# Mean of valid item embeddings per user, projected to item logits

A Trainium2 kernel in raw Bass, and a series of changes to it. Each change is traced through the code, then its result is given.

Users are handled in eight tiles of 128. For each tile DVE sorts the ids into a list of 40, Pool gathers 36 table rows per user as nine chunks of four into four `rows` buffers zeroed by ACT, and DVE adds them; a branch with further gathers serves users with more than 36 valid ids. PE transposes each mean, ACT and DVE split means and weights into high and low float32r parts, and PE sums three products per slice in PSUM for each block of 500 items, with tiles joining the block loop at `JOIN`. DVE adds the bias while it moves banks to `stage`, and SP loads weights and stores results. Counting semaphores order every handover between engines, while the order of calls in each engine's program decides which waits can be met.

## The reference

~~~python
import numpy as np
import jax
import jax.numpy as jnp
def _softmax(x, axis=-1):
    return jax.nn.softmax(x, axis=axis)
def _gelu(x):
    return jax.nn.gelu(x, approximate=True)
def _silu(x):
    return jax.nn.silu(x)
def _sigmoid(x):
    return jax.nn.sigmoid(x)
def _layernorm(x, axis=-1, eps=1e-05):
    m = jnp.mean(x, axis=axis, keepdims=True)
    v = jnp.var(x, axis=axis, keepdims=True)
    return (x - m) / jnp.sqrt(v + eps)
def _scatter_add(tgt, idx, src, axis=0):
    return tgt.at[idx].add(src)
def _segment_sum(src, seg, n):
    return jax.ops.segment_sum(src, seg, n)
kernel_name = 'mk_rec_standalone_d1_rec_r8_a6f00c'
def setup_inputs(seed: int=0):
    np.random.seed(seed)
    _w = jnp.asarray
    def _rec_inputs():
        import jax
        import jax.numpy as jnp
        _rk = jax.random.key(seed)
        r_sequence_ids = jax.random.randint(jax.random.fold_in(_rk, 1), (1024, 200), 35, 109962, jnp.int32)
        return r_sequence_ids
    r_sequence_ids = _rec_inputs()
    def _L0_rec_setup():
        import jax, jax.numpy as jnp
        import numpy as np
        N_ITEMS = 12500
        HIDDEN = 512
        BATCH = 64
        SEQ = 200
        key = jax.random.key(seed)
        k1, k2, k3 = jax.random.split(key, 3)
        sequence_ids = jax.random.randint(k1, (BATCH, SEQ), 0, 13750, dtype=jnp.int64 if jax.config.jax_enable_x64 else jnp.int32)
        emb_table = jax.random.normal(k2, (N_ITEMS, HIDDEN), dtype=jnp.float32) * 0.02
        proj_w = jax.random.normal(k3, (HIDDEN, N_ITEMS), dtype=jnp.float32) * 0.02
        proj_b = jnp.zeros((N_ITEMS,), dtype=jnp.float32)
        return {'sequence_ids': sequence_ids, 'emb_table': emb_table, 'proj_w': proj_w, 'proj_b': proj_b}
    _L0_rec_all = _L0_rec_setup()
    _L0_rec_in = {k: v for k, v in _L0_rec_all.items() if k in ('emb_table', 'proj_w', 'proj_b')}
    del _L0_rec_all
    return {'r_sequence_ids': r_sequence_ids, 'L0_rec_emb_table': _L0_rec_in['emb_table'], 'L0_rec_proj_w': _L0_rec_in['proj_w'], 'L0_rec_proj_b': _L0_rec_in['proj_b']}
def reference(r_sequence_ids, L0_rec_emb_table, L0_rec_proj_w, L0_rec_proj_b):
    import jax
    import jax.numpy as jnp
    def _L0_rec_ref(sequence_ids, emb_table, proj_w, proj_b):
        import jax, jax.numpy as jnp
        import numpy as np
        N_ITEMS = 12500
        HIDDEN = 512
        BATCH = 64
        SEQ = 200
        valid = sequence_ids < emb_table.shape[0]
        safe_ids = jnp.where(valid, sequence_ids, 0)
        seq_emb = emb_table[safe_ids]
        seq_emb = seq_emb * valid[..., None].astype(seq_emb.dtype)
        denom = jnp.maximum(valid.sum(axis=1, keepdims=True).astype(seq_emb.dtype), 1.0)
        user_repr = seq_emb.sum(axis=1) / denom
        logits = user_repr @ proj_w + proj_b
        return logits
    y = _L0_rec_ref(r_sequence_ids, L0_rec_emb_table, L0_rec_proj_w, L0_rec_proj_b)
    return y
_drawn_inputs = setup_inputs
def setup_inputs(seed=0):
    import zlib
    import numpy as np
    out = dict(_drawn_inputs(seed))
    spreads = {'L0_rec_proj_b': (0.0, 0.1)}
    factors = {'L0_rec_emb_table': 2.918, 'L0_rec_proj_w': 2.914}
    for name, (base, spread) in spreads.items():
        noise = np.random.default_rng([zlib.crc32(name.encode()), seed]).standard_normal(out[name].shape)
        drawn = base * np.exp(spread * noise) if base else spread * noise
        out[name] = jnp.asarray(drawn.astype(out[name].dtype))
    for name, factor in factors.items():
        out[name] = (out[name] * factor).astype(out[name].dtype)
    return out
~~~

## The kernel

This version passes the check below.

~~~python
import concourse.bass as bass
from concourse import mybir
from contextlib import ExitStack
def mean_embedding_projection(nc, ids, table, proj, bias, out, FAST=36,
                              JOIN=(0, 5, 10, 15, 20, 24, 29, 33)):
    F32, F32R, BF16 = mybir.dt.float32, mybir.dt.float32r, mybir.dt.bfloat16
    I32, U32 = mybir.dt.int32, mybir.dt.uint32
    ALU, ACT, AX = mybir.AluOpType, mybir.ActivationFunctionType, mybir.AxisListType
    P = 128
    USERS, SEQ = ids.shape
    ITEMS, HID = table.shape
    TILES = USERS // P
    K = HID // P
    TOP = 8
    BW = 500
    NB = ITEMS // BW
    CH = 4
    BACK = 2
    TURNS = TOP // BACK
    LISTED = -(-FAST // TOP) * TOP
    PARTS = FAST // CH
    CHUNKS = PARTS * TILES
    SORT_AT = (2, 3, 4, 5, 6)
    BLOCKS = JOIN[-1] + NB
    RAW, SPLIT, BIAS, STAGE, ROWS, LISTS = 2, 4, 3, 2, 4, 2
    POOL_TILES = 4
    BANKS = 6
    LEAD_W = 5
    LEAD_BIAS = 2
    PART_AT = (0, 32, 64)
    BIAS_ROWS = PART_AT[-1] + NB
    LEAD_LOW = SPLIT - 1
    HIGH_AFTER, LOW_AFTER, BIAS_AFTER = (5, 7), (4, 6), (2, 3)
    MORE = -(-(SEQ - FAST) // TOP)
    AGAIN = LISTED - FAST
    KEY_OPS = 4
    SORT_OPS = KEY_OPS + 2 * (LISTED // TOP)
    assert NB <= PART_AT[1] and BIAS_ROWS <= P
    assert len(SORT_AT) == LISTED // TOP and CH == 4 and PARTS >= 3 and NB * BW == ITEMS and PARTS * CH == FAST and TOP % CH == 0 and PARTS * POOL_TILES % ROWS == 0
    assert len(JOIN) == TILES and JOIN[0] == 0 and TILES % POOL_TILES == 0 and POOL_TILES % LISTS == 0
    def tiles(q):
        here = [t for t in range(TILES) if JOIN[t] <= q < JOIN[t] + NB]
        return here[0], len(here)
    def after_block(q):
        return sum(tiles(x)[1] for x in range(q + 1))
    most_tiles = max(tiles(q)[1] for q in range(BLOCKS))
    def due(q):
        def step(c):
            t, j = divmod(c, PARTS)
            return max(0, JOIN[t - 1] - 2 - (j + 1) * (JOIN[t - 1] - JOIN[t]) // PARTS)
        return [c for c in range(PARTS, CHUNKS) if step(c) == q]
    assert sorted(sum(map(due, range(BLOCKS)), [])) == list(range(PARTS, CHUNKS))
    def gathered(c):
        return CH * (c // ROWS + 1)
    w_view = proj.rearrange("(k p) n -> p k n", p=P)
    out_view = out.rearrange("(m p) n -> p m n", p=P)
    ids_view = ids.rearrange("(m p) s -> p m s", p=P)
    bias_view = bias.rearrange("(b n) -> b n", n=BW)
    ctx = ExitStack()
    with ctx:
        def sb(name, shape, dt):
            return ctx.enter_context(nc.sbuf_tensor(name, shape, dt))
        def sem(name):
            return ctx.enter_context(nc.semaphore(name))
        ids_sb = sb("ids_sb", [P, TILES, SEQ], I32)
        shift = sb("shift", [P, SEQ], F32)
        key = sb("key", [P, SEQ], F32)
        top = sb("top", [P, LISTED], F32)
        index = sb("index", [P, LISTS, LISTED], U32)
        count = sb("count", [P, TILES], F32)
        count1 = sb("count1", [P, TILES], F32)
        inv_count = sb("inv_count", [P, TILES], F32)
        limit = sb("limit", [P, MORE], I32)
        over = sb("over", [P, TILES, MORE], F32)
        ones = sb("ones", [P, 1], F32)
        zero = sb("zero", [P, 1], F32)
        hit = sb("hit", [1, TILES, MORE], F32)
        rounds_f = sb("rounds_f", [1, 2 * TILES], F32)
        need = sb("need", [1, 2 * TILES], I32)
        rows = sb("rows", [P, ROWS, CH, HID], F32)
        sums = sb("sums", [P, CH, HID], F32)
        total = sb("total", [P, HID], F32)
        mean = sb("mean", [P, HID], F32)
        ident = sb("ident", [P, P], F32)
        mean_hi = sb("mean_hi", [P, TILES, K * P], F32R)
        mean_lo = sb("mean_lo", [P, TILES, K * P], F32R)
        fb_key = sb("fb_key", [P, SEQ + AGAIN], F32)
        fb_top = sb("fb_top", [P, TOP], F32)
        fb_index = sb("fb_index", [P, TOP], U32)
        fb_rows = sb("fb_rows", [P, BACK + 1, HID], F32)
        w_raw = sb("w_raw", [P, RAW, K, BW], F32)
        w_hi = sb("w_hi", [P, SPLIT, K, BW], F32R)
        w_lo = sb("w_lo", [P, SPLIT, K, BW], F32R)
        bias_raw = sb("bias_raw", [BIAS_ROWS, BW], F32)
        bias_parts = sb("bias_parts", [BIAS_ROWS, BW], BF16)
        pick = sb("pick", [BIAS_ROWS, NB], BF16)
        bias_sb = sb("bias_sb", [P, BIAS, BW], F32)
        stage = sb("stage", [P, STAGE, most_tiles, BW], F32)
        valid = stage[:, 0].rearrange("p m n -> p (m n)")[:, 0:TILES * SEQ].rearrange("p (t s) -> p t s", t=TILES)
        acc = ctx.enter_context(nc.psum_tensor("acc", [P, BANKS, 512], F32))
        turned = ctx.enter_context(nc.psum_tensor("turned", [P, K * P], F32))
        overs = turned[0:1]
        spread = ctx.enter_context(nc.psum_tensor("spread", [P, 512], F32))
        s_ids0 = sem("first_ids_loaded")
        s_ids = sem("ids_loaded")
        s_const = sem("constants_set")
        s_ident = sem("identity_built")
        s_sort = sem("sort_steps")
        s_index = sem("index_ready")
        s_count = sem("count_steps")
        s_overs = sem("overs_summed")
        s_need = sem("needs_ready")
        s_zeroed = sem("chunks_zeroed")
        s_rows = [sem(f"rows_gathered{i}") for i in range(ROWS)]
        s_summed = sem("chunks_summed")
        s_folded = sem("sums_folded")
        s_mean = sem("means_ready")
        s_turned = sem("means_turned")
        s_mean_hi = sem("mean_hi_ready")
        s_mean_lo = sem("mean_lo_ready")
        s_fb = [sem(f"branch_steps{t}") for t in range(TILES)]
        s_fb_go = sem("branch_index_ready")
        s_fb_rows = sem("branch_rows_gathered")
        s_pool_passed = sem("pool_passed")
        s_dve_passed = sem("dve_passed")
        s_raw = [sem(f"w_loaded{i}") for i in range(RAW)]
        s_bias_zero = sem("bias_rows_zeroed")
        s_bias_raw = sem("bias_loaded")
        s_bias_hi = sem("bias_high_ready")
        s_bias_parts = sem("bias_split_steps")
        s_pick = sem("pick_steps")
        s_spread = sem("bias_spread")
        s_bias = sem("bias_ready")
        s_w_hi = sem("w_hi_ready")
        s_w_lo = sem("w_lo_ready")
        s_product = sem("products_done")
        s_moved = sem("banks_freed")
        s_stored = [sem(f"stored{i}") for i in range(STAGE)]
        block = ctx.enter_context(nc.Block())
        def further(engine, t):
            return (engine.value_load(need[0:1, bass.ds(t + TILES, 1)], min_val=0, max_val=MORE),
                    engine.value_load(need[0:1, bass.ds(t, 1)], min_val=0, max_val=MORE * TILES))
        @block.sync
        def _(sp):
            def load_w(q):
                if q >= RAW:
                    sp.wait_ge(s_w_lo, q - RAW + 1)
                sp.dma_start(w_raw[:, q % RAW], w_view[:, :, bass.ts(q % NB, BW)]).then_inc(s_raw[q % RAW], 16)
            sp.dma_start(ids_sb[:, 0], ids_view[:, 0]).then_inc(s_ids0, 16)
            sp.dma_start(ids_sb[:, 1:], ids_view[:, 1:]).then_inc(s_ids, 16)
            sp.wait_ge(s_bias_zero, 1)
            for at in PART_AT:
                sp.dma_start(bias_raw[at:at + NB], bias_view).then_inc(s_bias_raw, 16)
            for q in range(LEAD_W):
                load_w(q)
            for q in range(BLOCKS):
                if q + LEAD_W < BLOCKS:
                    load_w(q + LEAD_W)
                first, n = tiles(q)
                sp.wait_ge(s_moved, BANKS + after_block(q))
                sp.dma_start(out_view[:, first:first + n, bass.ts(q % NB, BW)],
                             stage[:, q % STAGE, 0:n]).then_inc(s_stored[q % STAGE], 16)
            for i in range(STAGE):
                sp.wait_ge(s_stored[i], 16 * len(range(i, BLOCKS, STAGE)))
        @block.gpsimd
        def _(pool):
            def alone():
                pool.sem_inc(s_pool_passed, 1)
            pool.memset(ident[:], 0.0).then_inc(s_ident, 1)
            pool.wait_ge(s_ident, 1)
            pool.affine_select(out=ident[:], in_=ident[:], compare_op=ALU.not_equal, fill=1.0, base=0,
                               pattern=[[-1, P]], channel_multiplier=1).then_inc(s_ident, 1)
            pool.iota(limit[:], pattern=[[TOP, MORE]], base=FAST, channel_multiplier=0).then_inc(s_ident, 1)
            def gather(dst, column):
                return pool.indirect_dma_start(
                    out=dst, out_offset=None, in_=table,
                    in_offset=bass.IndirectOffsetOnAxis(ap=column, axis=0),
                    bounds_check=ITEMS - 1, oob_is_err=False)
            with pool.Fori(0, TILES // POOL_TILES) as i:
                for tt in range(POOL_TILES):
                    t = POOL_TILES * i + tt
                    for j in range(PARTS):
                        buf = (PARTS * tt + j) % ROWS
                        if CH * j % TOP == 0:
                            pool.wait_ge(s_index, LISTED // TOP * t + (CH * j // TOP + 1))
                        pool.wait_ge(s_zeroed, PARTS * t + (j + 1))
                        alone()
                        for c in range(CH):
                            gather(rows[:, buf, c, :], index[:, tt % LISTS, CH * j + c:CH * j + c + 1]).then_inc(
                                s_rows[buf], 16)
                    pool.wait_ge(s_need, 1)
                    rounds, rounds_before = further(pool, t)
                    with pool.If(rounds > 0):
                        with pool.Fori(0, rounds) as r:
                            for turn in range(TURNS):
                                pool.wait_ge(s_fb_go, TURNS * (rounds_before + r) + (turn + 1))
                                alone()
                                for c in range(BACK):
                                    gather(fb_rows[:, c, :], fb_index[:, BACK * turn + c:BACK * turn + c + 1]).then_inc(
                                        s_fb_rows, 16)
        @block.scalar
        def _(act):
            def clear(c):
                if c >= ROWS:
                    act.wait_ge(s_summed, c - ROWS + 1)
                nc.scalar.activation(rows[:, c % ROWS].rearrange("p c d -> p (c d)"),
                                     zero[:, 0:1].to_broadcast([P, CH * HID]), ACT.Copy).then_inc(s_zeroed, 1)
            def w_high(q):
                if q >= SPLIT:
                    act.wait_ge(s_product, after_block(q - SPLIT))
                act.wait_ge(s_raw[q % RAW], 16 * (q // RAW + 1))
                nc.scalar.activation(w_hi[:, q % SPLIT], w_raw[:, q % RAW], ACT.Copy).then_inc(s_w_hi, 1)
            def mean_high(t):
                act.wait_ge(s_turned, t + 1)
                nc.scalar.activation(mean_hi[:, t], turned[:], ACT.Copy).then_inc(s_mean_hi, 1)
            def bias_copy(q):
                act.wait_ge(s_spread, q + 1)
                if q >= BIAS:
                    act.wait_ge(s_moved, BANKS + after_block(q - BIAS))
                nc.scalar.activation(bias_sb[:, q % BIAS], spread[:, 0:BW], ACT.Copy).then_inc(s_bias, 1)
            act.wait_ge(s_const, 1)
            for c in range(ROWS):
                clear(c)
            act.wait_ge(s_bias_raw, 16 * len(PART_AT))
            nc.scalar.activation(bias_parts[:], bias_raw[:], ACT.Copy).then_inc(s_bias_hi, 1)
            for q in range(RAW):
                w_high(q)
            for c in range(PARTS):
                clear(c + ROWS)
                if c in BIAS_AFTER:
                    bias_copy(BIAS_AFTER.index(c))
                if c in HIGH_AFTER:
                    w_high(RAW + HIGH_AFTER.index(c))
            mean_high(0)
            for q in range(BLOCKS):
                if q + LEAD_BIAS < BLOCKS:
                    bias_copy(q + LEAD_BIAS)
                for c in due(q):
                    if c + ROWS < CHUNKS:
                        clear(c + ROWS)
                if q + SPLIT < BLOCKS:
                    w_high(q + SPLIT)
                if q + 2 in JOIN:
                    mean_high(JOIN.index(q + 2))
        @block.vector
        def _(dve):
            def alone():
                dve.sem_inc(s_dve_passed, 1)
            def keys(dst, t, step, at):
                dve.tensor_scalar(shift[:], ids_sb[:, t], 0.0, float(ITEMS), ALU.is_lt, ALU.mult).then_inc(step, 1)
                dve.wait_ge(step, at + 1)
                dve.tensor_tensor(dst, shift[:], ids_sb[:, t], ALU.add).then_inc(step, 1)
                dve.wait_ge(step, at + 2)
                dve.tensor_scalar(dst, dst, 0.0, -1.0, ALU.max, ALU.mult).then_inc(step, 1)
                dve.wait_ge(step, at + 3)
                dve.tensor_scalar(dst, dst, float(ITEMS), 0.0, ALU.add, ALU.max).then_inc(step, 1)
                dve.wait_ge(step, at + 4)
            def sort(t, rounds=range(LISTED // TOP)):
                at = SORT_OPS * t
                if 0 in rounds:
                    keys(key[:], t, s_sort, at)
                for r in rounds:
                    eight = top[:, TOP * r:TOP * (r + 1)]
                    dve.max(eight, key[:]).then_inc(s_sort, 1)
                    dve.wait_ge(s_sort, at + KEY_OPS + 2 * r + 1)
                    dve.tensor_scalar(index[:, t % LISTS, TOP * r:TOP * (r + 1)], eight, -1.0, float(ITEMS),
                                      ALU.mult, ALU.add).then_inc(s_index, 1)
                    dve.match_replace(key[:], eight, key[:], -1.0).then_inc(s_sort, 1)
                    dve.wait_ge(s_sort, at + KEY_OPS + 2 * r + 2)
            def add_chunk(c):
                t, j = divmod(c, PARTS)
                if j == 0:
                    return
                if j == 1:
                    dve.wait_ge(s_rows[(c - 1) % ROWS], 16 * gathered(c - 1))
                else:
                    dve.wait_ge(s_summed, c)
                dve.wait_ge(s_rows[c % ROWS], 16 * gathered(c))
                dve.tensor_tensor(sums[:], rows[:, (c - 1) % ROWS] if j == 1 else sums[:], rows[:, c % ROWS],
                                  ALU.add).then_inc(s_summed, 2 if j == 1 else 1)
                if j == PARTS - 1:
                    half = CH // 2
                    dve.wait_ge(s_summed, c + 1)
                    dve.tensor_tensor(sums[:, 0:half], sums[:, 0:half], sums[:, half:], ALU.add).then_inc(s_folded, 1)
                    dve.wait_ge(s_folded, 2 * t + 1)
                    dve.tensor_tensor(total[:], sums[:, 0], sums[:, 1], ALU.add).then_inc(s_folded, 1)
            def mean_of(t):
                dve.wait_ge(s_folded, 2 * (t + 1))
                rounds, rounds_before = further(dve, t)
                with dve.If(rounds > 0):
                    keys(fb_key[:, 0:SEQ], t, s_fb[t], 0)
                    at = KEY_OPS
                    for r in range(LISTED // TOP):
                        dve.max(fb_top[:], fb_key[:, 0:SEQ]).then_inc(s_fb[t], 1)
                        dve.wait_ge(s_fb[t], at + 2 * r + 1)
                        dve.match_replace(fb_key[:, 0:SEQ], fb_top[:], fb_key[:, 0:SEQ], -1.0).then_inc(s_fb[t], 1)
                        dve.wait_ge(s_fb[t], at + 2 * r + 2)
                    at += 2 * (LISTED // TOP) + 1
                    dve.tensor_copy(fb_key[:, SEQ:], fb_top[:, TOP - AGAIN:]).then_inc(s_fb[t], 1)
                    dve.wait_ge(s_fb[t], at)
                    per_round = 2 * TURNS + 2
                    with dve.Fori(0, rounds) as r:
                        step = per_round * r + at
                        dve.max(fb_top[:], fb_key[:]).then_inc(s_fb[t], 1)
                        dve.wait_ge(s_fb[t], step + 1)
                        alone()
                        dve.match_replace(fb_key[:], fb_top[:], fb_key[:], -1.0).then_inc(s_fb[t], 1)
                        dve.tensor_scalar(fb_index[:], fb_top[:], -1.0, float(ITEMS), ALU.mult, ALU.add)
                        for turn in range(TURNS):
                            dve.memset(fb_rows[:, 0:BACK, :], 0.0).then_inc(s_fb_go, 1)
                            done = TURNS * (rounds_before + r) + (turn + 1)
                            dve.wait_ge(s_fb_rows, 16 * BACK * done)
                            dve.tensor_reduce(fb_rows[:, BACK, :],
                                              fb_rows[:, 0:BACK, :].rearrange("p c d -> p d c"),
                                              AX.X, ALU.add).then_inc(s_fb[t], 1)
                            dve.wait_ge(s_fb[t], step + (2 + 2 * turn + 1))
                            dve.tensor_tensor(total[:], total[:], fb_rows[:, BACK, :], ALU.add).then_inc(s_fb[t], 1)
                            dve.wait_ge(s_fb[t], step + (2 + 2 * turn + 2))
                            alone()
                dve.tensor_scalar(mean[:], total[:], inv_count[:, t:t + 1], None, ALU.mult).then_inc(s_mean, 1)
            def mean_low(t):
                dve.wait_ge(s_mean_hi, t + 1)
                dve.tensor_tensor(mean_lo[:, t], turned[:], mean_hi[:, t].bitcast(F32), ALU.subtract).then_inc(
                    s_mean_lo, 1)
            def w_low(q):
                dve.wait_ge(s_w_hi, q + 1)
                dve.tensor_tensor(w_lo[:, q % SPLIT], w_raw[:, q % RAW], w_hi[:, q % SPLIT].bitcast(F32),
                                  ALU.subtract).then_inc(s_w_lo, 1)
            def move_out(q):
                first, n = tiles(q)
                dve.wait_ge(s_bias, q + 1)
                if q >= STAGE:
                    dve.wait_ge(s_stored[q % STAGE], 16 * (q // STAGE))
                for r in range(after_block(q) - n, after_block(q)):
                    m = r - (after_block(q) - n)
                    dve.wait_ge(s_product, r + 1)
                    dve.tensor_tensor(stage[:, q % STAGE, m], acc[:, r % BANKS, 0:BW],
                                      bias_sb[:, q % BIAS], ALU.add).then_inc(s_moved, 1)
            dve.memset(zero[:], 0.0).then_inc(s_const, 1)
            dve.memset(bias_raw[:], 0.0).then_inc(s_bias_zero, 1)
            dve.memset(ones[:], 1.0).then_inc(s_moved, BANKS)
            dve.wait_ge(s_ids0, 16)
            sort(0)
            dve.wait_ge(s_ids, 16)
            dve.tensor_scalar(valid, ids_sb[:], float(ITEMS), None, ALU.is_lt).then_inc(s_count, 1)
            dve.wait_ge(s_count, 1)
            dve.tensor_reduce(count[:], valid, AX.X, ALU.add).then_inc(s_count, 1)
            dve.wait_ge(s_count, 2)
            dve.wait_ge(s_ident, 3)
            dve.tensor_tensor(over[:], count[:].rearrange("p (t o) -> p t o", o=1).to_broadcast([P, TILES, MORE]),
                              limit[:].rearrange("p (o r) -> p o r", o=1).to_broadcast([P, TILES, MORE]),
                              ALU.is_gt).then_inc(s_count, 1)
            dve.tensor_scalar(count1[:], count[:], 1.0, None, ALU.max).then_inc(s_count, 1)
            dve.wait_ge(s_count, 4)
            dve.reciprocal(inv_count[:], count1[:]).then_inc(s_count, 1)
            dve.wait_ge(s_ident, 2)
            low, lowest = (slice(at, at + NB) for at in PART_AT[1:])
            dve.tensor_tensor(pick[:], ident[0:BIAS_ROWS, 0:NB], ident[0:BIAS_ROWS, low], ALU.add).then_inc(s_pick, 1)
            dve.wait_ge(s_pick, 1)
            dve.tensor_tensor(pick[:], pick[:], ident[0:BIAS_ROWS, lowest], ALU.add).then_inc(s_pick, 1)
            dve.wait_ge(s_bias_hi, 1)
            dve.tensor_tensor(bias_parts[low], bias_raw[low], bias_parts[low], ALU.subtract)
            dve.tensor_tensor(bias_raw[lowest], bias_raw[lowest], bias_parts[lowest], ALU.subtract).then_inc(s_bias_parts, 1)
            dve.wait_ge(s_bias_parts, 1)
            dve.tensor_copy(bias_parts[lowest], bias_raw[lowest]).then_inc(s_bias_parts, 1)
            dve.wait_ge(s_bias_parts, 2)
            dve.tensor_tensor(bias_parts[lowest], bias_raw[lowest], bias_parts[lowest], ALU.subtract).then_inc(
                s_bias_parts, 1)
            for c in range(PARTS):
                add_chunk(c)
                if c == 2:
                    sort(1)
                if c == 3:
                    dve.wait_ge(s_count, 5)
                    dve.wait_ge(s_overs, 1)
                    dve.tensor_scalar(hit[:].rearrange("o t r -> o (t r)"), overs[0:1, 0:TILES * MORE], 1.0, None,
                                      ALU.min).then_inc(s_count, 1)
                    dve.wait_ge(s_count, 6)
                    dve.memset(rounds_f[:, 0:1], 0.0)
                    for t in range(1, TILES):
                        dve.tensor_reduce(rounds_f[:, t:t + 1], hit[:, 0:t].rearrange("o t r -> o (t r)"), AX.X, ALU.add)
                    dve.tensor_reduce(rounds_f[:, TILES:], hit[:], AX.X, ALU.add).then_inc(s_count, 1)
                    dve.wait_ge(s_count, 7)
                    dve.tensor_copy(need[:], rounds_f[:]).then_inc(s_need, 1)
                    dve.wait_ge(s_need, 1)
                if c in LOW_AFTER:
                    w_low(LOW_AFTER.index(c))
            mean_of(0)
            mean_low(0)
            for q in range(len(LOW_AFTER), LEAD_LOW):
                w_low(q)
            for q in range(BLOCKS):
                for c in due(q):
                    add_chunk(c)
                    if c // PARTS + 1 < TILES:
                        sort(c // PARTS + 1, [r for r in range(LISTED // TOP) if c % PARTS == SORT_AT[r]])
                if q + 2 in JOIN:
                    mean_of(JOIN.index(q + 2))
                if q + LEAD_LOW < BLOCKS:
                    w_low(q + LEAD_LOW)
                move_out(q)
                if q + 2 in JOIN:
                    mean_low(JOIN.index(q + 2))
        @block.tensor
        def _(pe):
            def turn(t):
                pe.wait_ge(s_mean, t + 1)
                if t:
                    pe.wait_ge(s_mean_lo, t)
                for k in range(K):
                    last = nc.tensor.transpose(turned[:, k * P:(k + 1) * P], mean[:, k * P:(k + 1) * P], ident[:])
                last.then_inc(s_turned, 1)
            def spread_bias(q, j):
                if q:
                    pe.wait_ge(s_bias, j + q)
                block = (j + q) % NB
                nc.tensor.matmul(spread[:, 0:BW], pick[:, bass.ds(block, 1)].to_broadcast([BIAS_ROWS, P]), bias_parts[:],
                                 start=True, stop=True).then_inc(s_spread, 1)
            def products(q, j):
                first, n = tiles(q)
                if q + LEAD_BIAS < BLOCKS:
                    spread_bias(q + LEAD_BIAS, j)
                pe.wait_ge(s_w_lo, j + (q + 1))
                buf = (j + q) % SPLIT
                for m in range(n):
                    r = j * n + (after_block(q) - n + m)
                    pe.wait_ge(s_moved, r + 1)
                    bank = acc[:, bass.ds(r % BANKS, 1), 0:BW].rearrange("p o n -> p (o n)")
                    for k in range(K):
                        hi, lo = (x[:, first + m, k * P:(k + 1) * P] for x in (mean_hi, mean_lo))
                        high, low = (x[:, bass.ds(buf, 1), k].rearrange("p o n -> p (o n)") for x in (w_hi, w_lo))
                        nc.tensor.matmul(bank, hi, high, start=k == 0, stop=False)
                        nc.tensor.matmul(bank, hi, low, start=False, stop=False)
                        last = nc.tensor.matmul(bank, lo, high, start=False, stop=k == K - 1)
                    last.then_inc(s_product, 1)
            pe.wait_ge(s_count, 3)
            pe.wait_ge(s_moved, BANKS)
            nc.tensor.matmul(overs[0:1, 0:TILES * MORE], ones[:], over[:].rearrange("p t r -> p (t r)"),
                             start=True, stop=True).then_inc(s_overs, 1)
            pe.wait_ge(s_pick, 2)
            pe.wait_ge(s_bias_parts, 3)
            for q in range(LEAD_BIAS):
                spread_bias(q, 0)
            pe.wait_ge(s_ident, 2)
            turn(0)
            q = 0
            while q < BLOCKS:
                first, n = tiles(q)
                pe.wait_ge(s_mean_lo, first + n)
                if q + 1 in JOIN:
                    turn(JOIN.index(q + 1))
                run = 1
                while q + run < BLOCKS and tiles(q + run) == (first, n) and q + run + 1 not in JOIN \
                        and q + run != BLOCKS - LEAD_BIAS:
                    run += 1
                if run > 1:
                    with pe.Fori(0, run) as j:
                        products(q, j)
                else:
                    products(q, 0)
                q += run
_INS = ["r_sequence_ids", "L0_rec_emb_table", "L0_rec_proj_w", "L0_rec_proj_b"]
def kernel(**inputs):
    import numpy as _np
    import concourse.bacc as _bacc
    from concourse import mybir as _mybir
    from concourse.bass_utils import run_bass_kernel_spmd as _run
    nc = _bacc.Bacc("TRN2", target_bir_lowering=False, num_devices=1)
    arrays, args = {}, []
    for name in _INS:
        a = _np.ascontiguousarray(inputs[name])
        arrays[f"in_{name}_dram"] = a
        args.append(nc.dram_tensor(f"in_{name}_dram", a.shape, _mybir.dt.from_np(a.dtype), kind="ExternalInput").ap())
    shape = (arrays["in_r_sequence_ids_dram"].shape[0], arrays["in_L0_rec_proj_w_dram"].shape[1])
    args.append(nc.dram_tensor("out_0_dram", shape, _mybir.dt.float32, kind="ExternalOutput").ap())
    mean_embedding_projection(nc, *args)
    r = _run(nc, [arrays], core_ids=[0])
    return r.results[0]["out_0_dram"]
~~~

## The check

Each version is built for the chip and then run in the instruction-level simulator with its race detector on. The run must end, and the outputs must be finite and agree with the reference within bounds. A version can fail by a data race (a PSUM bank conflict among them), a semaphore race, a deadlock, NaN or inf, wrong values, a read of memory that it has not written, or a refusal by the build. The simulator fills memory that was never written with NaN and refuses most reads of bytes that still belong to an earlier tile.

## Change 1, to the kernel above

~~~diff
--- before.py
+++ after.py
@@ -2,7 +2,7 @@
 from concourse import mybir
 from contextlib import ExitStack
 def mean_embedding_projection(nc, ids, table, proj, bias, out, FAST=36,
-                              JOIN=(0, 5, 10, 15, 20, 24, 29, 33)):
+                              JOIN=(0, 6, 11, 16, 21, 26, 31, 36)):
     F32, F32R, BF16 = mybir.dt.float32, mybir.dt.float32r, mybir.dt.bfloat16
     I32, U32 = mybir.dt.int32, mybir.dt.uint32
     ALU, ACT, AX = mybir.AluOpType, mybir.ActivationFunctionType, mybir.AxisListType
@@ -20,7 +20,6 @@
     LISTED = -(-FAST // TOP) * TOP
     PARTS = FAST // CH
     CHUNKS = PARTS * TILES
-    SORT_AT = (2, 3, 4, 5, 6)
     BLOCKS = JOIN[-1] + NB
     RAW, SPLIT, BIAS, STAGE, ROWS, LISTS = 2, 4, 3, 2, 4, 2
     POOL_TILES = 4
@@ -30,13 +29,13 @@
     PART_AT = (0, 32, 64)
     BIAS_ROWS = PART_AT[-1] + NB
     LEAD_LOW = SPLIT - 1
-    HIGH_AFTER, LOW_AFTER, BIAS_AFTER = (5, 7), (4, 6), (2, 3)
+    HIGH_AFTER, LOW_AFTER, BIAS_AFTER = (5, 7), (4, 5, 7), (2, 3)
     MORE = -(-(SEQ - FAST) // TOP)
     AGAIN = LISTED - FAST
     KEY_OPS = 4
     SORT_OPS = KEY_OPS + 2 * (LISTED // TOP)
     assert NB <= PART_AT[1] and BIAS_ROWS <= P
-    assert len(SORT_AT) == LISTED // TOP and CH == 4 and PARTS >= 3 and NB * BW == ITEMS and PARTS * CH == FAST and TOP % CH == 0 and PARTS * POOL_TILES % ROWS == 0
+    assert CH == 4 and PARTS >= 3 and NB * BW == ITEMS and PARTS * CH == FAST and TOP % CH == 0 and PARTS * POOL_TILES % ROWS == 0
     assert len(JOIN) == TILES and JOIN[0] == 0 and TILES % POOL_TILES == 0 and POOL_TILES % LISTS == 0
     def tiles(q):
         here = [t for t in range(TILES) if JOIN[t] <= q < JOIN[t] + NB]
@@ -255,11 +254,10 @@
                 dve.wait_ge(step, at + 3)
                 dve.tensor_scalar(dst, dst, float(ITEMS), 0.0, ALU.add, ALU.max).then_inc(step, 1)
                 dve.wait_ge(step, at + 4)
-            def sort(t, rounds=range(LISTED // TOP)):
+            def sort(t):
                 at = SORT_OPS * t
-                if 0 in rounds:
-                    keys(key[:], t, s_sort, at)
-                for r in rounds:
+                keys(key[:], t, s_sort, at)
+                for r in range(LISTED // TOP):
                     eight = top[:, TOP * r:TOP * (r + 1)]
                     dve.max(eight, key[:]).then_inc(s_sort, 1)
                     dve.wait_ge(s_sort, at + KEY_OPS + 2 * r + 1)
@@ -392,8 +390,8 @@
             for q in range(BLOCKS):
                 for c in due(q):
                     add_chunk(c)
-                    if c // PARTS + 1 < TILES:
-                        sort(c // PARTS + 1, [r for r in range(LISTED // TOP) if c % PARTS == SORT_AT[r]])
+                    if c % PARTS == 0 and c // PARTS + 1 < TILES:
+                        sort(c // PARTS + 1)
                 if q + 2 in JOIN:
                     mean_of(JOIN.index(q + 2))
                 if q + LEAD_LOW < BLOCKS:
~~~

The change spaces `JOIN` at 6 then 5 blocks, extends `LOW_AFTER` to three entries, and makes `sort` handle a tile in one call at that tile's predecessor's first chunk. Two things are to be checked: whether all gathers reading an `index` list have finished when `sort` rewrites it, and whether every `clear` wait on `s_summed` is met by an `add_chunk` that DVE can reach.

`sort(t+1)` writes list (t+1) % 2, last read by the gathers of tile t-1, and is called at chunk 9t. `due` puts chunk 8 of tile t-1 in block `JOIN[t-1]` - 2 and chunk 9t one block later; for t = 1 the whole first loop comes before. Each chunk adds 4 x 16 to its `s_rows`, and `add_chunk` waits for `16 * gathered(c)`, at j = 1 also for chunk j = 0. These are full counts, so all gathers of tile t-1 have landed and the list is free.

`clear(c + ROWS)` waits for `s_summed` at c + 1. `add_chunk` adds 0 at j = 0, 2 at j = 1, then 1, so the clear behind chunk 9t needs `add_chunk(9t+1)`. For t = 1 both are in block 0. Otherwise ACT parks in block q = `JOIN[t-1]` - 1, having issued `w_high(q+3)`, `bias_copy(q+2)` and `mean_high(t-1)`. DVE and PE need nothing more from ACT for block q, and DVE opens block q + 1 with that add, so the wait is met. `w_low(2)`, now after c = 7, needs `w_high(2)`, which ACT issues behind `clear(9)` and so behind `add_chunk(5)`, with `load_w(2)` released by `w_low(0)` after c = 4.

Verdict: it passes the check.

Result: the version passed the check.

## Change 2, on top of change 1

~~~diff
--- before.py
+++ after.py
@@ -35,7 +35,7 @@
     KEY_OPS = 4
     SORT_OPS = KEY_OPS + 2 * (LISTED // TOP)
     assert NB <= PART_AT[1] and BIAS_ROWS <= P
-    assert CH == 4 and PARTS >= 3 and NB * BW == ITEMS and PARTS * CH == FAST and TOP % CH == 0 and PARTS * POOL_TILES % ROWS == 0
+    assert NB * BW == ITEMS and PARTS * CH == FAST and TOP % CH == 0 and PARTS * POOL_TILES % ROWS == 0
     assert len(JOIN) == TILES and JOIN[0] == 0 and TILES % POOL_TILES == 0 and POOL_TILES % LISTS == 0
     def tiles(q):
         here = [t for t in range(TILES) if JOIN[t] <= q < JOIN[t] + NB]
@@ -74,10 +74,9 @@
         ones = sb("ones", [P, 1], F32)
         zero = sb("zero", [P, 1], F32)
         hit = sb("hit", [1, TILES, MORE], F32)
-        rounds_f = sb("rounds_f", [1, 2 * TILES], F32)
+        sums = sb("sums", [1, 2 * TILES], F32)
         need = sb("need", [1, 2 * TILES], I32)
-        rows = sb("rows", [P, ROWS, CH, HID], F32)
-        sums = sb("sums", [P, CH, HID], F32)
+        rows = sb("rows", [P, ROWS, CH + 1, HID], F32)
         total = sb("total", [P, HID], F32)
         mean = sb("mean", [P, HID], F32)
         ident = sb("ident", [P, P], F32)
@@ -112,7 +111,6 @@
         s_zeroed = sem("chunks_zeroed")
         s_rows = [sem(f"rows_gathered{i}") for i in range(ROWS)]
         s_summed = sem("chunks_summed")
-        s_folded = sem("sums_folded")
         s_mean = sem("means_ready")
         s_turned = sem("means_turned")
         s_mean_hi = sem("mean_hi_ready")
@@ -185,7 +183,7 @@
                         pool.wait_ge(s_zeroed, PARTS * t + (j + 1))
                         alone()
                         for c in range(CH):
-                            gather(rows[:, buf, c, :], index[:, tt % LISTS, CH * j + c:CH * j + c + 1]).then_inc(
+                            gather(rows[:, buf, 1 + c, :], index[:, tt % LISTS, CH * j + c:CH * j + c + 1]).then_inc(
                                 s_rows[buf], 16)
                     pool.wait_ge(s_need, 1)
                     rounds, rounds_before = further(pool, t)
@@ -202,7 +200,7 @@
             def clear(c):
                 if c >= ROWS:
                     act.wait_ge(s_summed, c - ROWS + 1)
-                nc.scalar.activation(rows[:, c % ROWS].rearrange("p c d -> p (c d)"),
+                nc.scalar.activation(rows[:, c % ROWS, 1:, :].rearrange("p c d -> p (c d)"),
                                      zero[:, 0:1].to_broadcast([P, CH * HID]), ACT.Copy).then_inc(s_zeroed, 1)
             def w_high(q):
                 if q >= SPLIT:
@@ -266,24 +264,16 @@
                     dve.match_replace(key[:], eight, key[:], -1.0).then_inc(s_sort, 1)
                     dve.wait_ge(s_sort, at + KEY_OPS + 2 * r + 2)
             def add_chunk(c):
-                t, j = divmod(c, PARTS)
-                if j == 0:
-                    return
-                if j == 1:
-                    dve.wait_ge(s_rows[(c - 1) % ROWS], 16 * gathered(c - 1))
-                else:
+                j = c % PARTS
+                if j:
                     dve.wait_ge(s_summed, c)
                 dve.wait_ge(s_rows[c % ROWS], 16 * gathered(c))
-                dve.tensor_tensor(sums[:], rows[:, (c - 1) % ROWS] if j == 1 else sums[:], rows[:, c % ROWS],
-                                  ALU.add).then_inc(s_summed, 2 if j == 1 else 1)
-                if j == PARTS - 1:
-                    half = CH // 2
-                    dve.wait_ge(s_summed, c + 1)
-                    dve.tensor_tensor(sums[:, 0:half], sums[:, 0:half], sums[:, half:], ALU.add).then_inc(s_folded, 1)
-                    dve.wait_ge(s_folded, 2 * t + 1)
-                    dve.tensor_tensor(total[:], sums[:, 0], sums[:, 1], ALU.add).then_inc(s_folded, 1)
+                start = 0 if j else 1
+                dst = rows[:, (c + 1) % ROWS, 0, :] if j < PARTS - 1 else total[:]
+                dve.tensor_reduce(dst, rows[:, c % ROWS, start:, :].rearrange("p c d -> p d c"), AX.X,
+                                  ALU.add).then_inc(s_summed, 1)
             def mean_of(t):
-                dve.wait_ge(s_folded, 2 * (t + 1))
+                dve.wait_ge(s_summed, PARTS * (t + 1))
                 rounds, rounds_before = further(dve, t)
                 with dve.If(rounds > 0):
                     keys(fb_key[:, 0:SEQ], t, s_fb[t], 0)
@@ -374,19 +364,17 @@
                     dve.tensor_scalar(hit[:].rearrange("o t r -> o (t r)"), overs[0:1, 0:TILES * MORE], 1.0, None,
                                       ALU.min).then_inc(s_count, 1)
                     dve.wait_ge(s_count, 6)
-                    dve.memset(rounds_f[:, 0:1], 0.0)
+                    dve.memset(sums[:, 0:1], 0.0)
                     for t in range(1, TILES):
-                        dve.tensor_reduce(rounds_f[:, t:t + 1], hit[:, 0:t].rearrange("o t r -> o (t r)"), AX.X, ALU.add)
-                    dve.tensor_reduce(rounds_f[:, TILES:], hit[:], AX.X, ALU.add).then_inc(s_count, 1)
+                        dve.tensor_reduce(sums[:, t:t + 1], hit[:, 0:t].rearrange("o t r -> o (t r)"), AX.X, ALU.add)
+                    dve.tensor_reduce(sums[:, TILES:], hit[:], AX.X, ALU.add).then_inc(s_count, 1)
                     dve.wait_ge(s_count, 7)
-                    dve.tensor_copy(need[:], rounds_f[:]).then_inc(s_need, 1)
+                    dve.tensor_copy(need[:], sums[:]).then_inc(s_need, 1)
                     dve.wait_ge(s_need, 1)
                 if c in LOW_AFTER:
                     w_low(LOW_AFTER.index(c))
             mean_of(0)
             mean_low(0)
-            for q in range(len(LOW_AFTER), LEAD_LOW):
-                w_low(q)
             for q in range(BLOCKS):
                 for c in due(q):
                     add_chunk(c)
~~~

The change gives each `rows` buffer an extra slot for a running sum, replaces the adds and folds with one `tensor_reduce` per chunk, and drops `s_folded` and the leftover `w_low` loop. Two things are to be checked: whether the carry in slot 0 stays clear of ACT's zeroing and Pool's gathers until it is read, and whether `w_low` still runs once for every block.

Reduction c writes its sum to `rows[:, (c + 1) % ROWS, 0, :]`, and reduction c + 1 reads it after waiting for `s_summed` at c + 1, each chunk now adding 1. ACT's `clear` writes `rows[:, c % ROWS, 1:, :]`, 4 x 512 elements, and Pool's gathers write `rows[:, buf, 1 + c, :]`, slots 1 to 4. Neither touches slot 0, which reduction c + 4 is the first that can write again, behind its reader. At j = 0 `start` is 1, which skips the old carry; at j = 8 the sum goes to `total`, and `mean_of` waits for 9(t+1). The carry holds.

Slots 1 to 4 are read after `16 * gathered(c)` and zeroed again after `s_summed` reaches c + 1, which is that same reduction.

`LOW_AFTER` has three entries, giving `w_low` for blocks 0, 1 and 2. `LEAD_LOW` is 3, so the deleted loop ran over `range(3, 3)`, which is empty. The block loop gives blocks 3 to 60, and `BLOCKS` is 36 + 25 = 61. That makes 61 increments of `s_w_lo`, equal to PE's largest wait.

Verdict: it passes the check.

Result: the version passed the check.

## Change 3, on top of change 1

~~~diff
--- before.py
+++ after.py
@@ -29,7 +29,7 @@
     PART_AT = (0, 32, 64)
     BIAS_ROWS = PART_AT[-1] + NB
     LEAD_LOW = SPLIT - 1
-    HIGH_AFTER, LOW_AFTER, BIAS_AFTER = (5, 7), (4, 5, 7), (2, 3)
+    HIGH_AFTER, LOW_AFTER, BIAS_AFTER = (5, 7), (4, 6), (2, 3)
     MORE = -(-(SEQ - FAST) // TOP)
     AGAIN = LISTED - FAST
     KEY_OPS = 4
@@ -43,12 +43,15 @@
     def after_block(q):
         return sum(tiles(x)[1] for x in range(q + 1))
     most_tiles = max(tiles(q)[1] for q in range(BLOCKS))
-    def due(q):
-        def step(c):
+    def before(q):
+        return after_block(q - 1) if q > 0 else q
+    def due(q, m):
+        def at(c):
             t, j = divmod(c, PARTS)
-            return max(0, JOIN[t - 1] - 2 - (j + 1) * (JOIN[t - 1] - JOIN[t]) // PARTS)
-        return [c for c in range(PARTS, CHUNKS) if step(c) == q]
-    assert sorted(sum(map(due, range(BLOCKS)), [])) == list(range(PARTS, CHUNKS))
+            first, last = before(JOIN[t - 1] - 2), before(JOIN[t] - 2)
+            return max(0, first - (j + 1) * (first - last) // PARTS)
+        return [c for c in range(PARTS, CHUNKS) if at(c) == before(q) + m]
+    assert sorted(c for q in range(BLOCKS) for m in range(tiles(q)[1]) for c in due(q, m)) == list(range(PARTS, CHUNKS))
     def gathered(c):
         return CH * (c // ROWS + 1)
     w_view = proj.rearrange("(k p) n -> p k n", p=P)
@@ -234,9 +237,10 @@
             for q in range(BLOCKS):
                 if q + LEAD_BIAS < BLOCKS:
                     bias_copy(q + LEAD_BIAS)
-                for c in due(q):
-                    if c + ROWS < CHUNKS:
-                        clear(c + ROWS)
+                for m in range(tiles(q)[1]):
+                    for c in due(q, m):
+                        if c + ROWS < CHUNKS:
+                            clear(c + ROWS)
                 if q + SPLIT < BLOCKS:
                     w_high(q + SPLIT)
                 if q + 2 in JOIN:
@@ -282,6 +286,11 @@
                     dve.tensor_tensor(sums[:, 0:half], sums[:, 0:half], sums[:, half:], ALU.add).then_inc(s_folded, 1)
                     dve.wait_ge(s_folded, 2 * t + 1)
                     dve.tensor_tensor(total[:], sums[:, 0], sums[:, 1], ALU.add).then_inc(s_folded, 1)
+            def add_due(q, m):
+                for c in due(q, m):
+                    add_chunk(c)
+                    if c % PARTS == 0 and c // PARTS + 1 < TILES:
+                        sort(c // PARTS + 1)
             def mean_of(t):
                 dve.wait_ge(s_folded, 2 * (t + 1))
                 rounds, rounds_before = further(dve, t)
@@ -331,6 +340,8 @@
                     dve.wait_ge(s_stored[q % STAGE], 16 * (q // STAGE))
                 for r in range(after_block(q) - n, after_block(q)):
                     m = r - (after_block(q) - n)
+                    if m:
+                        add_due(q, m)
                     dve.wait_ge(s_product, r + 1)
                     dve.tensor_tensor(stage[:, q % STAGE, m], acc[:, r % BANKS, 0:BW],
                                       bias_sb[:, q % BIAS], ALU.add).then_inc(s_moved, 1)
@@ -388,10 +399,7 @@
             for q in range(len(LOW_AFTER), LEAD_LOW):
                 w_low(q)
             for q in range(BLOCKS):
-                for c in due(q):
-                    add_chunk(c)
-                    if c % PARTS == 0 and c // PARTS + 1 < TILES:
-                        sort(c // PARTS + 1)
+                add_due(q, 0)
                 if q + 2 in JOIN:
                     mean_of(JOIN.index(q + 2))
                 if q + LEAD_LOW < BLOCKS:
~~~

The change schedules chunk additions by bank within a block, calling `add_due` inside `move_out`, and returns `LOW_AFTER` to two entries. Two things are to be checked: whether each tile's last chunk is folded into `total` before its `mean_of`, and whether every `clear` that ACT issues before `mean_high` has its `s_summed` wait met by an `add_chunk` that DVE runs before the matching `mean_low`.

`at` puts a tile's chunk j = 8 at exactly `last`, which is `before(JOIN[t] - 2)`: block `JOIN[t]` - 2, bank m = 0. `add_due(q, 0)` runs ahead of `mean_of` in that block, so the fold into `total` comes before its reader, and this place holds.

For tile 4, `before(14)` is 25 and `before(19)` is 43. Chunk 36 (j = 0) falls at 25 + 2 = 27, the third bank of block 14, whose `r` runs from 25 to 27. Chunk 37 falls at 25 + 4 = 29, in block 15. `add_chunk(36)` returns without an increment, so `s_summed` stays at 36 until `add_chunk(37)` adds 2.

In block 14 ACT meets chunk 36 and issues `clear(40)`, which waits for `s_summed` at 37, ahead of `mean_high(3)`. DVE ends block 14 with `mean_low(3)`, which waits for `s_mean_hi` at 4; only tiles 0 to 2 have raised it. The fourth increment stands behind `clear(40)` on ACT, and `add_chunk(37)` stands behind `mean_low(3)` on DVE. The circle is closed and neither engine can move.

Verdict: it deadlocks.

Result: the version deadlocked.

~~~text
DeadlockException: Deadlock detected!
simulate(): machine quiescent with 8 timeline(s) still parked — deadlock:
  Core 0: ACT waits for DVE, DVE waits for ACT.
  The program has branches, so an instruction said to be still to come may never run.
  Core 0: ACT is stuck at I-1499 (Activation, kernel.py:208): chunks_summed (Sem114) is 36 and must be >= 37. DVE I-2858 (TensorTensor, kernel.py:281) would add 2, but comes 5 instructions after I-2849, where DVE is stuck; 31 more instructions would add to it.
  Core 0: DVE is stuck at I-2849 (TensorTensor, kernel.py:330): mean_hi_ready (Sem118) is 3 and must be >= 4. ACT I-1504 (Activation, kernel.py:217) would add 1, but comes 3 instructions after I-1499, where ACT is stuck; 4 more instructions would add to it.
[cut]
~~~

## Change 4, to the kernel above

~~~diff
--- before.py
+++ after.py
@@ -387,13 +387,11 @@
                     w_low(LOW_AFTER.index(c))
             mean_of(0)
             mean_low(0)
-            for q in range(len(LOW_AFTER), LEAD_LOW):
-                w_low(q)
             for q in range(BLOCKS):
                 for c in due(q):
                     add_chunk(c)
-                    if c // PARTS + 1 < TILES:
-                        sort(c // PARTS + 1, [r for r in range(LISTED // TOP) if c % PARTS == SORT_AT[r]])
+                    if c % PARTS == 0 and c // PARTS + 1 < TILES:
+                        sort(c // PARTS + 1)
                 if q + 2 in JOIN:
                     mean_of(JOIN.index(q + 2))
                 if q + LEAD_LOW < BLOCKS:
~~~

The change removes the loop that called `w_low` between `mean_low(0)` and the block loop, and sorts each later tile in one call at its predecessor's first chunk. Two things are to be checked: whether all gathers reading an `index` list have finished when `sort` rewrites it, and whether `w_low` runs once for every block, so that `w_lo` and `s_w_lo` match what PE waits for.

`sort(t+1)` rewrites the list that tile t-1 used, at chunk 9t. DVE has by then run `add_chunk` for all chunks of tile t-1, with waits for `16 * gathered(c)`; a chunk's four gathers add 64, so these are full counts. The gathers have landed, and the list is free.

`LOW_AFTER` is `(4, 6)`, so the first loop calls `w_low(0)` and `w_low(1)`. `LEAD_LOW` is 3, and the block loop starts at `w_low(3)`. The deleted loop, over `range(2, 3)`, held the only call of `w_low(2)`. In block 0 `w_low(3)` fills `w_lo[:, 3]` and raises `s_w_lo` to 3. PE's block 2 waits for exactly 3, passes, and its `low` operand is `w_lo[:, 2]`.

The first write to that slot is `w_low(6)`, which waits for `s_w_hi` at 7. `w_high(6)` waits for `s_product` at 3, after PE's block 2. PE therefore always reads `w_lo[:, 2]` before anything has written it. There is a second fault: 2 + 55 = 57 increments against a final wait for 58 in block 57, which PE would meet much later.

Verdict: it reads memory that it has not written, or goes out of bounds.

Result: the version read memory that it had not written, or went out of bounds.

~~~text
RuntimeError: Attempt to read data for sbuf tensor w_lo (id: 34) accessed memory that's uninitialized
~~~

## Change 5, on top of change 1

~~~diff
--- before.py
+++ after.py
@@ -43,12 +43,15 @@
     def after_block(q):
         return sum(tiles(x)[1] for x in range(q + 1))
     most_tiles = max(tiles(q)[1] for q in range(BLOCKS))
-    def due(q):
-        def step(c):
+    def before(q):
+        return after_block(q - 1) if q > 0 else q
+    def due(q, m):
+        def at(c):
             t, j = divmod(c, PARTS)
-            return max(0, JOIN[t - 1] - 2 - (j + 1) * (JOIN[t - 1] - JOIN[t]) // PARTS)
-        return [c for c in range(PARTS, CHUNKS) if step(c) == q]
-    assert sorted(sum(map(due, range(BLOCKS)), [])) == list(range(PARTS, CHUNKS))
+            first, last = before(JOIN[t - 1] - 2), before(JOIN[t] - 2)
+            return max(0, first - (j + 1) * (first - last) // PARTS)
+        return [c for c in range(PARTS, CHUNKS) if at(c) == before(q) + m]
+    assert sorted(c for q in range(BLOCKS) for m in range(tiles(q)[1]) for c in due(q, m)) == list(range(PARTS, CHUNKS))
     def gathered(c):
         return CH * (c // ROWS + 1)
     w_view = proj.rearrange("(k p) n -> p k n", p=P)
@@ -204,6 +207,10 @@
                     act.wait_ge(s_summed, c - ROWS + 1)
                 nc.scalar.activation(rows[:, c % ROWS].rearrange("p c d -> p (c d)"),
                                      zero[:, 0:1].to_broadcast([P, CH * HID]), ACT.Copy).then_inc(s_zeroed, 1)
+            def clear_behind(c):
+                for x in {0: [], 1: [c - 1, c]}.get(c % PARTS, [c]):
+                    if x + ROWS < CHUNKS:
+                        clear(x + ROWS)
             def w_high(q):
                 if q >= SPLIT:
                     act.wait_ge(s_product, after_block(q - SPLIT))
@@ -225,7 +232,7 @@
             for q in range(RAW):
                 w_high(q)
             for c in range(PARTS):
-                clear(c + ROWS)
+                clear_behind(c)
                 if c in BIAS_AFTER:
                     bias_copy(BIAS_AFTER.index(c))
                 if c in HIGH_AFTER:
@@ -234,9 +241,9 @@
             for q in range(BLOCKS):
                 if q + LEAD_BIAS < BLOCKS:
                     bias_copy(q + LEAD_BIAS)
-                for c in due(q):
-                    if c + ROWS < CHUNKS:
-                        clear(c + ROWS)
+                for m in range(tiles(q)[1]):
+                    for c in due(q, m):
+                        clear_behind(c)
                 if q + SPLIT < BLOCKS:
                     w_high(q + SPLIT)
                 if q + 2 in JOIN:
@@ -282,6 +289,11 @@
                     dve.tensor_tensor(sums[:, 0:half], sums[:, 0:half], sums[:, half:], ALU.add).then_inc(s_folded, 1)
                     dve.wait_ge(s_folded, 2 * t + 1)
                     dve.tensor_tensor(total[:], sums[:, 0], sums[:, 1], ALU.add).then_inc(s_folded, 1)
+            def add_due(q, m):
+                for c in due(q, m):
+                    add_chunk(c)
+                    if c % PARTS == 0 and c // PARTS + 1 < TILES:
+                        sort(c // PARTS + 1)
             def mean_of(t):
                 dve.wait_ge(s_folded, 2 * (t + 1))
                 rounds, rounds_before = further(dve, t)
@@ -331,6 +343,8 @@
                     dve.wait_ge(s_stored[q % STAGE], 16 * (q // STAGE))
                 for r in range(after_block(q) - n, after_block(q)):
                     m = r - (after_block(q) - n)
+                    if m:
+                        add_due(q, m)
                     dve.wait_ge(s_product, r + 1)
                     dve.tensor_tensor(stage[:, q % STAGE, m], acc[:, r % BANKS, 0:BW],
                                       bias_sb[:, q % BIAS], ALU.add).then_inc(s_moved, 1)
@@ -388,10 +402,7 @@
             for q in range(len(LOW_AFTER), LEAD_LOW):
                 w_low(q)
             for q in range(BLOCKS):
-                for c in due(q):
-                    add_chunk(c)
-                    if c % PARTS == 0 and c // PARTS + 1 < TILES:
-                        sort(c // PARTS + 1)
+                add_due(q, 0)
                 if q + 2 in JOIN:
                     mean_of(JOIN.index(q + 2))
                 if q + LEAD_LOW < BLOCKS:
~~~

The change schedules chunk additions by bank inside `move_out` and adds `clear_behind`, which issues the clears for a tile's first two chunks together. Two things are to be checked: whether `clear_behind` zeroes every later chunk's `rows` buffer exactly once and in order, and whether each `clear` ahead of `mean_high` waits only for an `add_chunk` that DVE runs before the matching `mean_low`.

`clear_behind(c)` issues nothing at j = 0, clears for c - 1 and c at j = 1, and one clear for c otherwise. Chunks 0 to 8 come from the first loop and 9 to 71 from `due`, whose assertion lists each once; `at` never decreases, so they come in order. The clears are 4 to 71, after the four at the start: 72 in all, each chunk once.

`clear(x + ROWS)` waits for `s_summed` at x + 1. `add_chunk(c)` adds 2 at j = 1 and 1 later, reaching c + 1 each time, so both clears of a pair and every single clear need only `add_chunk(c)`. DVE runs that add in the same block q, in `add_due(q, 0)` or inside `move_out(q)`, both ahead of `mean_low`.

For tile 4, chunk 36 falls at `r` = 27 in block 14 and chunk 37 at `r` = 29 in block 15. ACT's last clear before `mean_high(3)` is `clear(39)`, for chunk 35, needing 36; `add_due(14, 0)` supplies it. DVE's earlier steps in block q need `w_high(q+3)` and `bias_copy(q)`, issued in ACT's earlier blocks, so these waits are met.

Verdict: it passes the check.

Result: the version passed the check.

## Change 6, on top of change 5

~~~diff
--- before.py
+++ after.py
@@ -29,7 +29,7 @@
     PART_AT = (0, 32, 64)
     BIAS_ROWS = PART_AT[-1] + NB
     LEAD_LOW = SPLIT - 1
-    HIGH_AFTER, LOW_AFTER, BIAS_AFTER = (5, 7), (4, 5, 7), (2, 3)
+    HIGH_AFTER, LOW_AFTER, BIAS_AFTER = (5, 7), (4, 6), (2, 3)
     MORE = -(-(SEQ - FAST) // TOP)
     AGAIN = LISTED - FAST
     KEY_OPS = 4
@@ -232,7 +232,7 @@
             for q in range(RAW):
                 w_high(q)
             for c in range(PARTS):
-                clear_behind(c)
+                clear(c + ROWS)
                 if c in BIAS_AFTER:
                     bias_copy(BIAS_AFTER.index(c))
                 if c in HIGH_AFTER:
~~~

The change returns `LOW_AFTER` to two entries, leaving `w_low(2)` to the loop after `mean_low(0)`, and calls `clear(c + ROWS)` directly in ACT's first chunk loop. Two things are to be checked: whether the direct calls and the later `clear_behind` calls together zero each chunk once with `s_summed` waits that can be met, and whether everything before `w_low(2)` can finish without it.

ACT's first loop issues `clear(4)` to `clear(12)`, waiting for `s_summed` at 1 to 9. `add_chunk(1)` raises it to 2 from buffers zeroed at the start, and `add_chunk(c)` then raises it to c + 1. In the block loop `clear_behind(9)` issues nothing and `clear_behind(10)` issues `clear(13)` and `clear(14)`, needing 10 and 11; `add_chunk(10)` gives 11. The rest run to `clear(71)`: 4 + 9 + 59 = 72, each chunk once. Every clear in the block loop needs an add that DVE runs in the same block, before that block's `mean_low`.

`w_low(2)` follows `mean_low(0)`. `load_w(2)` and `load_w(3)` need `s_w_lo` at 1 and 2, from `w_low(0)` after c = 4 and `w_low(1)` after c = 6, so `w_high(2)` and `w_high(3)` finish in ACT's first loop. `mean_high(0)` needs `s_turned`, PE's `turn(0)` needs `s_mean`, and `mean_low(0)` needs `s_mean_hi`; none uses `w_lo`.

SP waits in `load_w(4)` for 3, with only later loads and stores behind it. PE first wants 3 in block 2, and 2 + 1 + 58 = 61 calls cover `BLOCKS`.

Verdict: it passes the check.

Result: the version passed the check.
